# A change to a kernel

A Trainium2 kernel in Tile for eight cores. Each change is traced through the code before it is run; then its result is given, and at the end why.

## The inputs

From the reference program:

~~~python
kernel_name = 'mk_adj_ffn_d2_adj_r2_6b20e5'
~~~

The reference program's inputs, by name, type and shape, before any split over the cores:

~~~text
x: bfloat16 [16, 512, 256]
adj: bfloat16 [16, 512, 512]
L0_gnn_W1: bfloat16 [256, 256]
L0_gnn_b1: bfloat16 [256]
L0_gnn_W2: bfloat16 [256, 256]
L0_gnn_b2: bfloat16 [256]
L0_gnn_W3: bfloat16 [256, 256]
L0_gnn_b3: bfloat16 [256]
L0_ffn_Wr: bfloat16 [8, 256]
L0_ffn_br: bfloat16 [8]
L0_ffn_W1: bfloat16 [8, 256, 512]
L0_ffn_b1: bfloat16 [8, 512]
L0_ffn_W2: bfloat16 [8, 512, 256]
L0_ffn_b2: bfloat16 [8, 256]
L1_gnn_Wp: bfloat16 [8, 256, 32]
L1_gnn_bp: bfloat16 [8, 32]
L1_gnn_C: bfloat16 [8, 32, 32]
L1_ffn_gate_w: bfloat16 [64, 256]
L1_ffn_w1: bfloat16 [64, 256, 128]
L1_ffn_w3: bfloat16 [64, 256, 128]
L1_ffn_w2: bfloat16 [64, 128, 256]
L1_ffn_sw1: bfloat16 [256, 256]
L1_ffn_sw3: bfloat16 [256, 256]
L1_ffn_sw2: bfloat16 [256, 256]
~~~

## The kernel

This version passes the check below. Parts that the changes do not touch are left out, as marked.

~~~python
from contextlib import ExitStack
import concourse.bass as bass
import concourse.tile as tile
from concourse import mybir
from concourse.kernels.custom_comms.mesh import tile_mesh_allgather_device
F32 = mybir.dt.float32
BF16 = mybir.dt.bfloat16
I32 = mybir.dt.int32
ALU = mybir.AluOpType
ACT = mybir.ActivationFunctionType
AX = mybir.AxisListType
GROUPS = [list(range(8))]
MAGIC = 12582912.0
NBLK = 80
NSLOT = 64 * NBLK
UNITS = (4, 2)
DUMP = 100000.0
LAG = 14.0
def input_shard_spec():
    return {}
def kernel(tc, ins, outs):
    nc = tc.nc
    pid = nc.partition_id()
    es = ExitStack()
    with es:
        W = es.enter_context(tc.tile_pool(name="W", bufs=1))
        sb = es.enter_context(tc.tile_pool(name="sb", bufs=2))
        ps = es.enter_context(tc.tile_pool(name="ps", bufs=3, space=bass.MemoryType.PSUM))
        pS = es.enter_context(tc.tile_pool(name="pS", bufs=2, space=bass.MemoryType.PSUM))
        dr = es.enter_context(tc.tile_pool(name="dr", bufs=1, space=bass.MemoryType.DRAM))
        def psf(shape, name):
            return ps.tile(shape, F32, name=name, tag="g")
        def psb(shape, name):
            return ps.tile(shape, BF16, name=name, tag="g")
        xin, adjr = [], []
        for g in range(2):
            xi = W.tile([128, 4, 256], BF16, name=f"xin{g}")
            xin.append(xi)
        for g in range(2):
            ar = sb.tile([128, 4, 512], BF16, name=f"adjr{g}", tag="adjr", bufs=1)
            adjr.append(ar)
        def load_x(g):
            nc.sync.dma_start(
                out=xin[g][:],
                in_=ins["x"][bass.ds(pid + 8 * g, 1), :, :].rearrange("o (t p) d -> p (o t) d", p=128),
            )
        def load_adj(g):
            nc.sync.dma_start(
                out=adjr[g][:],
                in_=ins["adj"][bass.ds(pid + 8 * g, 1), :, :].rearrange("o (t p) d -> p (o t) d", p=128),
            )
        load_x(0)
        load_adj(0)
        gW1 = W.tile([128, 2, 256], BF16, name="gW1")
        gW2 = W.tile([128, 2, 256], BF16, name="gW2")
        gW3 = W.tile([128, 2, 256], BF16, name="gW3")
        rows = W.tile([1, 520], BF16, name="rows")
        brow = W.tile([38, 128], BF16, name="brow")
        b2e = W.tile([8, 256], BF16, name="b2e")
        rin = W.tile([72, 256], BF16, name="rin")
        Wp = W.tile([128, 2, 256], BF16, name="Wp")
        Craw = W.tile([128, 2, 32], BF16, name="Craw")
        s13 = W.tile([128, 2, 2, 256], BF16, name="s13")
        s2 = W.tile([128, 2, 256], BF16, name="s2")
        nc.scalar.dma_start(out=gW1[:], in_=ins["L0_gnn_W1"][:, :].rearrange("(p k) h -> p k h", k=2))
        nc.scalar.dma_start(out=brow[0:2, :], in_=ins["L0_gnn_b1"][:].rearrange("(a b) -> a b", b=128))
        nc.scalar.dma_start(out=brow[2:4, :], in_=ins["L0_gnn_b2"][:].rearrange("(a b) -> a b", b=128))
        nc.scalar.dma_start(out=brow[4:36, :], in_=ins["L0_ffn_b1"][:, :].rearrange("e (a b) -> (e a) b", b=128))
        nc.scalar.dma_start(out=brow[36:38, :], in_=ins["L1_gnn_bp"][:, :].rearrange("(a h) j -> a (h j)", a=2))
        nc.sync.dma_start(out=gW2[:], in_=ins["L0_gnn_W2"][:, :].rearrange("(k p) h -> p k h", k=2))
        nc.sync.dma_start(out=gW3[:], in_=ins["L0_gnn_W3"][:, :].rearrange("(k p) h -> p k h", k=2))
        nc.sync.dma_start(out=rows[:, 0:256], in_=ins["L0_gnn_b3"][:].unsqueeze(0))
        nc.sync.dma_start(out=rin[64:72, :], in_=ins["L0_ffn_Wr"][:, :])
        nc.sync.dma_start(out=rin[0:64, :], in_=ins["L1_ffn_gate_w"][:, :])
        nc.sync.dma_start(out=Craw[:], in_=ins["L1_gnn_C"][:, :, :].rearrange("(a h) j k -> (h j) a k", a=2))
        load_x(1)
        nc.sync.dma_start(out=rows[:, 512:520], in_=ins["L0_ffn_br"][:].unsqueeze(0))
        nc.sync.dma_start(out=b2e[:], in_=ins["L0_ffn_b2"][:, :])
        nc.sync.dma_start(out=rows[:, 256:512], in_=ins["L1_gnn_bp"][:, :].rearrange("h j -> (h j)").unsqueeze(0))
        load_adj(1)
        for k in range(2):
            nc.sync.dma_start(
                out=Wp[:, k, :].rearrange("p (h j) -> p h j", h=8),
                in_=ins["L1_gnn_Wp"][:, :, :].rearrange("h (p k) j -> k p h j", k=2)[k],
            )
        nc.sync.dma_start(out=s13[:, 0], in_=ins["L1_ffn_sw1"][:, :].rearrange("(p k) h -> p k h", k=2))
        nc.sync.dma_start(out=s13[:, 1], in_=ins["L1_ffn_sw3"][:, :].rearrange("(p k) h -> p k h", k=2))
        nc.sync.dma_start(out=s2[:], in_=ins["L1_ffn_sw2"][:, :].rearrange("(k p) d -> p k d", p=128))
        wcat = dr.tile([64, 3, 128, 256], BF16, name="wcat")
        pieces = [(4 * q, w) for q in range(16) for w in range(3)]
        def copy_weights(n):
            for _ in range(n):
                q, w = pieces.pop(0)
                src = ins["L1_ffn_" + ("w1", "w3", "w2")[w]][q : q + 4].rearrange("e a b -> e (a b)")
                last_c[:] = [nc.sync.dma_start(out=wcat[q : q + 4, w].rearrange("e p f -> e (p f)"), in_=src)]
        last_c = []
        copy_weights(16)
        identf = W.tile([128, 128], F32, name="identf")
        nc.gpsimd.memset(identf[:], 0.0)
        nc.gpsimd.affine_select(
            out=identf[:], in_=identf[:], compare_op=ALU.not_equal, fill=1.0, base=0,
            pattern=[[-1, 128]], channel_multiplier=1,
        )
        ident = W.tile([128, 128], BF16, name="ident")
        nc.vector.tensor_copy(out=ident[:], in_=identf[:])
        ones = W.tile([128, 128], BF16, name="ones")
        nc.vector.memset(ones[:], 1.0)
        onesf = W.tile([128, 128], F32, name="onesf")
        nc.gpsimd.memset(onesf[:], 1.0)
        tri = W.tile([128, 128], BF16, name="tri")
# ... lines 111 to 114 left out
        hmask = W.tile([128, 4, 32], BF16, name="hmask")
# ... lines 116 to 123 left out
        iotp = W.tile([NBLK, 1], F32, name="iotp")
        nc.gpsimd.iota(iotp[:], pattern=[[0, 1]], base=0, channel_multiplier=1,
                       allow_small_or_imprecise_dtypes=True)
        rtri = W.tile([128, 8, 8], F32, name="rtri")
# ... lines 128 to 131 left out
        before = W.tile([128, 8], F32, name="before")
        nc.gpsimd.dma_start(out=before[:], in_=rtri[:, bass.ds(pid, 1), :].rearrange("p o r -> p (o r)"))
        iot8 = W.tile([128, 8], F32, name="iot8")
        nc.gpsimd.iota(iot8[:], pattern=[[1, 8]], base=0, channel_multiplier=0, allow_small_or_imprecise_dtypes=True)
        iotd = W.tile([128, 8], F32, name="iotd")
        nc.gpsimd.iota(iotd[:], pattern=[[128, 8]], base=0, channel_multiplier=1,
                       allow_small_or_imprecise_dtypes=True)
        nhalf = W.tile([128, 8], F32, name="nhalf")
        nc.gpsimd.memset(nhalf[:], -0.5)
        ebase = W.tile([128, 8], F32, name="ebase")
        nc.gpsimd.memset(ebase[:], 2.718281828459045)
        zero = W.tile([128, 512], BF16, name="zero")
        nc.vector.memset(zero[:], 0.0)
        scratch = [dr.tile([512 * UNITS[g] + 1024, 256], BF16, name=f"scr{g}") for g in range(2)]
        ybuf = [dr.tile([512 * UNITS[g], 256], BF16, name=f"yb{g}") for g in range(2)]
        scrf = dr.tile([NSLOT + 1024, 256], BF16, name="scrf")
        ybf = dr.tile([NSLOT, 256], BF16, name="ybf")
        def zero_fill(eng, buf, n):
            for i in range(0, n, 2560):
                m = min(2560, n - i)
                eng.dma_start(
                    out=buf[i : i + m, :].rearrange("(a p b) d -> p a (b d)", p=128, b=2),
                    in_=zero[:].unsqueeze(1).broadcast_to([128, m // 256, 512]),
                )
        pb = psb([128, 38], "pb")
        nc.tensor.transpose(pb[:], brow[:], ident[0:38, 0:38])
        bcol = W.tile([128, 38], F32, name="bcol")
        nc.vector.tensor_copy(out=bcol[:], in_=pb[:])
        b1col = W.tile([128, 8, 4], F32, name="b1col")
# ... lines 161 to 164 left out
        rT = W.tile([128, 2, 72], BF16, name="rT")
        nc.vector.tensor_copy(out=rT[:], in_=pr[:])
        Cbd0 = W.tile([128, 2, 4, 32], BF16, name="Cbd0")
# ... lines 168 to 174 left out
        Cbd = W.tile([128, 2, 128], BF16, name="Cbd")
        nc.vector.tensor_copy(out=Cbd[:], in_=pc[:])
        everyc = [W.tile([128, 8, 64], F32, name=f"everyc{g}") for g in range(2)]
        last_pow = []
        left = W.tile([128, 64], F32, name="left")
        def layernorm(x, g, newton=False):
            st = sb.tile([128, 4, 6], F32, name="lnst", tag="lnst")
            mv = sb.tile([128, 4, 2], F32, name="lnmv", tag="lnmv")
# ... lines 183 to 185 left out
            ve = sb.tile([128, 4], F32, name="lnve", tag="lnve")
            nc.vector.tensor_scalar(out=ve[:], in0=mv[:, :, 1], scalar1=1e-5, scalar2=None, op0=ALU.add)
            rs = sb.tile([128, 4], F32, name="lnrs", tag="lnrs")
            if newton:
# ... lines 190 to 194 left out
                for _ in range(3):
                    sq = sb.tile([128, 4], F32, name="lnsq")
# ... lines 197 to 204 left out
            xn = sb.tile([128, 4, 256], BF16, name="xn", tag=f"xn{g}", bufs=1)
# ... lines 206 to 211 left out
        def transp(xn, g, bufs=1):
            xT = sb.tile([128, 2, 512], BF16, name="xT", tag=f"xT{g}", bufs=bufs)
            pt = psb([128, 2, 512], "pt")
            for t in range(4):
                for k in range(2):
                    nc.tensor.transpose(pt[:, k, 128 * t : 128 * t + 128], xn[:, t, k::2], ident[:])
            nc.vector.tensor_copy(out=xT[:], in_=pt[:])
            return xT
        def graph(g):
            adjT = sb.tile([128, 4, 512], BF16, name="adjT", tag=f"adjT{g}", bufs=1)
# ... lines 222 to 233 left out
            x1 = sb.tile([128, 4, 256], F32, name="x1", tag=f"x1{g}", bufs=1)
            for li, (w, bi) in enumerate(((gW1, 0), (gW2, 2), (gW3, None))):
                sup = sb.tile([128, 4, 256], BF16, name="sup", tag=f"sup{g}", bufs=1)
# ... lines 237 to 246 left out
                if li < 2:
                    xT = sb.tile([128, 2, 512], BF16, name="xT", tag=f"xT{g}", bufs=1)
# ... lines 249 to 289 left out
            lg = sb.tile([128, 4, 8], F32, name="lg", tag=f"lg{g}", bufs=1)
            nc.vector.tensor_copy(out=lg[:], in_=pl[:])
            yield
            mx = sb.tile([128, 4, 8], F32, name="mx", tag=f"mx{g}", bufs=1)
            for t in range(4):
                nc.vector.max(out=mx[:, t], in_=lg[:, t])
            comb = sb.tile([128, 4, 8], F32, name="comb", tag=f"comb{g}", bufs=1)
            sel = sb.tile([128, 4, 8], BF16, name="sel")
# ... lines 298 to 305 left out
            act = sb.tile([128, 8], F32, name="act")
            nc.vector.tensor_reduce(out=act[:], in_=pn[:].rearrange("p t e -> p e t"), axis=AX.X, op=ALU.add)
            nc.vector.tensor_scalar(out=act[:], in0=act[:], scalar1=0.0, scalar2=None, op0=ALU.is_gt)
            cum = sb.tile([128, 8], F32, name="cum")
# ... lines 310 to 312 left out
            nact = sb.tile([1, 1], I32, name="nact", tag=f"nact{g}", bufs=1)
            nc.vector.tensor_copy(out=nact[:], in_=cum[0:1, 7:8])
            nc.vector.tensor_tensor(out=cum[:], in0=cum[:], in1=act[:], op=ALU.subtract)
            sel8 = sb.tile([128, 8, 8], F32, name="sel8", tag=f"sel8{g}", bufs=1)
# ... lines 317 to 323 left out
            eid = sb.tile([1, 8, 8], F32, name="eid")
# ... lines 325 to 327 left out
            eidf = sb.tile([1, 8], F32, name="eidf")
            nc.vector.tensor_reduce(out=eidf[:], in_=eid[:], axis=AX.X, op=ALU.add)
            eidi = sb.tile([1, 8], I32, name="eidi", tag=f"eidi{g}", bufs=1)
            nc.vector.tensor_copy(out=eidi[:], in_=eidf[:])
            yield
            df = sb.tile([128, 4, 8], F32, name="df")
# ... lines 334 to 336 left out
            th = sb.tile([128, 4, 8], F32, name="th")
            nc.scalar.activation(out=th[:], in_=df[:], func=ACT.Tanh, scale=0.5)
            dn = sb.tile([128, 4, 8], F32, name="dn")
            nc.vector.tensor_scalar(out=dn[:], in0=th[:], scalar1=1.0, scalar2=None, op0=ALU.add)
            nc.vector.reciprocal(out=dn[:], in_=dn[:])
            ex = sb.tile([128, 4, 8], F32, name="ex")
            nc.vector.tensor_scalar(out=ex[:], in0=dn[:], scalar1=2.0, scalar2=-1.0, op0=ALU.mult, op1=ALU.add)
            sm = sb.tile([128, 4], F32, name="sm")
# ... lines 345 to 351 left out
            combj = sb.tile([128, 8, 4], F32, name="combj", tag=f"combj{g}", bufs=1)
            prod = sb.tile([128, 8, 4, 8], F32, name="prod", bufs=1)
# ... lines 354 to 364 left out
            combT = sb.tile([8, 512], BF16, name="combT", tag=f"combT{g}", bufs=1)
# ... lines 366 to 377 left out
            def experts(js):
                _, ers = nc.values_load_multi_w_load_instructions(
                    eidi[0:1, js[0] : js[0] + len(js)], engines=[mybir.EngineType.SP], min_val=0, max_val=7
                )
                for j, er in zip(js, ers):
                    rare = js[0] > 0
                    ew = sb.tile([128, 2, 1024], BF16, name="ew", tag="ewr" if rare else "ew", bufs=1 if rare else 4)
                    eb = sb.tile([128, 4], F32, name="eb", tag="ebr" if rare else "eb", bufs=1 if rare else 4)
                    nc.sync.dma_start(
                        out=ew[:, 0].rearrange("p (k h) -> p k h", k=2),
                        in_=ins["L0_ffn_W1"][bass.ds(er, 1), :, :].rearrange("o (p k) h -> p (o k) h", k=2),
                    )
                    nc.sync.dma_start(
                        out=ew[:, 1].rearrange("p (k d) -> p k d", k=4),
                        in_=ins["L0_ffn_W2"][bass.ds(er, 1), :, :].rearrange("o (k p) d -> p (o k) d", p=128),
                    )
                    le = nc.sync.dma_start(
                        out=eb[:], in_=b1col[:, bass.ds(er, 1), :].rearrange("p o k -> p (o k)")
                    )
                    wl.append((ew, eb))
                if js[0] == 0:
                    with tc.issue_after(le.ins):
                        copy_weights(16 if g == 0 else len(pieces))
                for j in js:
                    ew, eb = wl[j]
                    hT = [
                        sb.tile([128, 512], BF16, name="hT", tag="hTr" if rare else "hT", bufs=4 if rare else 6)
                        for _ in range(4)
                    ]
                    for ht in range(4):
                        ph = psf([128, 512], "phe" + "ab"[g])
                        for k in range(2):
                            nc.tensor.matmul(
                                ph[:], ew[:, 0, 512 * k + 128 * ht : 512 * k + 128 * ht + 128], xT[:, k],
                                start=(k == 0), stop=(k == 1),
                            )
                        nc.scalar.activation(
                            out=hT[ht][:], in_=ph[:], func=ACT.Gelu, bias=eb[:, ht : ht + 1], scale=1.0
                        )
                        yield
                    for h in range(2):
                        py = psf([128, 2, 256], "py" + "ab"[g])
                        for t in range(2):
                            n = 2 * h + t
                            for ht in range(4):
                                nc.tensor.matmul(
                                    py[:, t], hT[ht][:, 128 * n : 128 * n + 128], ew[:, 1, 256 * ht : 256 * ht + 256],
                                    start=(ht == 0), stop=(ht == 3),
                                )
                        for t in range(2):
                            n = 2 * h + t
                            nc.vector.scalar_tensor_tensor(
                                out=x2[:, n], in0=py[:, t], scalar=combj[:, j, n : n + 1], in1=x2[:, n],
                                op0=ALU.mult, op1=ALU.add,
                            )
                        yield
            wl = []
            yield from experts([0, 1, 2, 3])
            nar = nc.values_load(nact[0:1, 0:1], min_val=1, max_val=8)
            with tc.If(nar > 4):
                with tc.manual_schedule():
                    for j in range(4, 8):
                        for _ in experts([j]):
                            pass
            yield 'ffn'
            xT = transp(layernorm(x2, g, g == 1), g)
            yield
            XpT = sb.tile([128, 2, 512], BF16, name="XpT", bufs=1)
            XcT = sb.tile([128, 2, 512], BF16, name="XcT", bufs=1)
            XpR = sb.tile([128, 4, 256], BF16, name="XpR", bufs=1)
            for a in range(2):
                pp = psf([128, 512], "ppT" + "ab"[g])
                for k in range(2):
                    nc.tensor.matmul(
                        pp[:], Wp[:, k, 128 * a : 128 * a + 128], xT[:, k], start=(k == 0), stop=(k == 1)
                    )
                nc.scalar.activation(
                    out=XpT[:, a], in_=pp[:], func=ACT.Identity, bias=bcol[:, 36 + a : 37 + a], scale=1.0
                )
                pp = psf([128, 512], "pcT" + "ab"[g])
                nc.tensor.matmul(pp[:], Cbd[:, a], XpT[:, a], start=True, stop=True)
                nc.scalar.copy(out=XcT[:, a], in_=pp[:])
                yield
            for h in range(2):
                pp = psf([128, 2, 256], "ppR" + "ab"[g])
                for t in range(2):
                    n = 2 * h + t
                    for k in range(2):
                        nc.tensor.matmul(
                            pp[:, t], xT[:, k, 128 * n : 128 * n + 128], Wp[:, k], start=(k == 0), stop=False
                        )
                    nc.tensor.matmul(pp[:, t], ones[0:1, :], rows[:, 256:512], start=False, stop=True)
                nc.scalar.copy(out=XpR[:, 2 * h : 2 * h + 2], in_=pp[:])
                yield
            x3 = x2
            for a in range(2):
                pav = ps.tile([128, 4, 128], F32, name="pav", bufs=1)
# ... lines 475 to 477 left out
                for mt in range(4):
                    for hp in range(2):
                        pS_ = pS.tile([128, 2, 512], F32, name="pS")
# ... lines 481 to 487 left out
                        sm_ = sb.tile([128, 2, 512], BF16, name="sm_")
# ... lines 489 to 492 left out
                        at = sb.tile([128, 2, 512], BF16, name="at")
                        nc.scalar.activation(out=at[:], in_=sm_[:], func=ACT.Tanh)
                        for hh in range(2):
                            h4 = 2 * hp + hh
                            for n in range(4):
                                nc.tensor.matmul(
                                    pav[:, n, 32 * h4 : 32 * h4 + 32], at[:, hh, 128 * n : 128 * n + 128],
                                    XpR[:, mt, 128 * a + 32 * h4 : 128 * a + 32 * h4 + 32],
                                    start=False, stop=(mt == 3 and h4 == 3 and n == 3),
                                )
                        yield
                nc.vector.scalar_tensor_tensor(
                    out=x3[:, :, 128 * a : 128 * a + 128], in0=pav[:], scalar=0.0,
                    in1=x2[:, :, 128 * a : 128 * a + 128], op0=ALU.max, op1=ALU.add,
                )
            yield 'gnn'
            xn = layernorm(x3, g, g == 1)
            xT = transp(xn, g)
            yield
            pl = psf([128, 4, 64], "pl2" + "ab"[g])
            for t in range(4):
                for k in range(2):
                    nc.tensor.matmul(
                        pl[:, t], xT[:, k, 128 * t : 128 * t + 128], rT[:, k, 0:64], start=(k == 0), stop=(k == 1)
                    )
            lg = sb.tile([128, 4, 64], F32, name="lg2", bufs=1)
            nc.vector.tensor_copy(out=lg[:], in_=pl[:])
            yield
            mx = sb.tile([128, 4, 8], F32, name="mx2", tag=f"mx2{g}", bufs=1)
            for t in range(4):
                nc.vector.max(out=mx[:, t], in_=lg[:, t])
            oh = sb.tile([128, 2, 4, 64], BF16, name="oh", tag=f"oh{g}", bufs=1)
            for k in range(2):
# ... lines 526 to 528 left out
            ohs = sb.tile([128, 4, 64], BF16, name="ohs", tag=f"ohs{g}", bufs=1)
            nc.vector.tensor_tensor(out=ohs[:], in0=oh[:, 0], in1=oh[:, 1], op=ALU.add)
            yield
            pp = psf([128, 5, 64], "pos" + "ab"[g])
            for t in range(4):
                nc.tensor.matmul(pp[:, t], tri[:], ohs[:, t], start=True, stop=(t == 0))
                for u in range(t):
                    nc.tensor.matmul(pp[:, t], ones[:], ohs[:, u], start=False, stop=(u == t - 1))
            for t in range(4):
                nc.tensor.matmul(pp[:, 4], ones[:], ohs[:, t], start=(t == 0), stop=(t == 3))
            pos = sb.tile([128, 5, 64], F32, name="pos", tag=f"pos{g}", bufs=1)
            nc.vector.tensor_copy(out=pos[:], in_=pp[:])
            yield
            tot = pos[:, 4]
            tile_mesh_allgather_device(tc, everyc[g][:], tot, "R p f -> S p R f", replica_groups=GROUPS)
            gsum = sb.tile([128, 8, 64], F32, name="gsum", bufs=1)
            nc.vector.tensor_tensor(
                out=gsum[:], in0=everyc[g][:], in1=before[:].unsqueeze(2).broadcast_to([128, 8, 64]), op=ALU.mult
            )
            goff = sb.tile([128, 64], F32, name="goff", bufs=1)
            nc.vector.tensor_reduce(out=goff[:], in_=gsum[:].rearrange("p r e -> p e r"), axis=AX.X, op=ALU.add)
            nval = sb.tile([128, 64], F32, name="nval", tag=f"nval{g}", bufs=1)
            if g == 0:
                nc.vector.tensor_scalar(
                    out=nval[:], in0=goff[:], scalar1=-1.0, scalar2=512.0, op0=ALU.mult, op1=ALU.add
                )
            else:
                nc.vector.tensor_tensor(out=nval[:], in0=left[:], in1=goff[:], op=ALU.subtract)
            nc.vector.scalar_tensor_tensor(
                out=nval[:], in0=nval[:], scalar=0.0, in1=tot, op0=ALU.max, op1=ALU.min
            )
            nbk = sb.tile([128, 64], F32, name="nbk", tag=f"nbk{g}", bufs=1)
# ... lines 561 to 564 left out
            bend = sb.tile([128, 64], F32, name="bend", tag=f"bend{g}", bufs=1)
# ... lines 566 to 568 left out
            cmp = sb.tile([NBLK, 64], F32, name="cmp", bufs=1)
            nc.vector.tensor_scalar(out=cmp[:], in0=bend[0:NBLK, :], scalar1=iotp[:], scalar2=None, op0=ALU.is_le)
            ebk = sb.tile([NBLK, 1], F32, name="ebk")
            nc.vector.tensor_reduce(out=ebk[:], in_=cmp[:], axis=AX.X, op=ALU.add)
            pe = psf([1, NBLK], "pe" + "ab"[g])
            nc.tensor.matmul(pe[:], ebk[:], identf[0:NBLK, 0:NBLK], start=True, stop=True)
            ebi = sb.tile([1, NBLK], I32, name="ebi", tag=f"ebi{g}", bufs=1)
            nc.vector.tensor_scalar(out=ebi[:], in0=pe[:], scalar1=63.0, scalar2=None, op0=ALU.min)
            yield
            base = sb.tile([128, 64], F32, name="base")
            nc.vector.tensor_tensor(out=base[:], in0=bend[:], in1=nbk[:], op=ALU.subtract)
            nc.vector.tensor_scalar(out=base[:], in0=base[:], scalar1=64.0, scalar2=None, op0=ALU.mult)
            sl = sb.tile([128, 4, 64], F32, name="sl", bufs=1)
            nc.vector.tensor_tensor(
# ... lines 583 to 590 left out
            slk = sb.tile([128, 8], F32, name="slk", tag=f"slk{g}", bufs=1)
            tmp = sb.tile([128, 2, 4, 64], F32, name="tmp", bufs=1)
# ... lines 593 to 599 left out
            def scatter(buf, lim):
                far = sb.tile([128, 8], F32, name="far")
                nc.vector.tensor_scalar(out=far[:], in0=iotd[:], scalar1=float(lim), scalar2=None, op0=ALU.add)
                inn = sb.tile([128, 8], F32, name="inn")
                nc.vector.tensor_scalar(out=inn[:], in0=slk[:], scalar1=float(lim), scalar2=None, op0=ALU.is_lt)
                dst = sb.tile([128, 8], F32, name="dst")
                nc.vector.tensor_tensor(out=dst[:], in0=slk[:], in1=far[:], op=ALU.subtract)
                nc.vector.tensor_tensor(out=dst[:], in0=dst[:], in1=inn[:], op=ALU.mult)
                sli = sb.tile([128, 8], I32, name="sli", tag=f"sli{g}", bufs=1)
                nc.vector.tensor_tensor(out=sli[:], in0=dst[:], in1=far[:], op=ALU.add)
                prev_sc = []
                for k in range(2):
                    for t in range(4):
                        sc = nc.gpsimd.indirect_dma_start(
                            out=buf[:, :],
                            out_offset=bass.IndirectOffsetOnAxis(ap=sli[:, 4 * k + t : 4 * k + t + 1], axis=0),
                            in_=xn[:, t],
                            in_offset=None,
                        )
                        for p in prev_sc:
                            tc.declare_no_dep(sc.ins, p, reason="scatters write distinct slots")
                        prev_sc.append(sc.ins)
                slm = sb.tile([128, 8], I32, name="slm", tag=f"slm{g}", bufs=1)
                nc.vector.tensor_scalar(out=slm[:], in0=slk[:], scalar1=float(lim - 1), scalar2=None, op0=ALU.min)
                return slm
            lim = 512 * UNITS[g]
            slm = scatter(scratch[g], lim)
            if g == 0:
                nc.vector.tensor_reduce(
                    out=left[:], in_=everyc[0][:].rearrange("p r e -> p e r"), axis=AX.X, op=ALU.add
                )
                nc.vector.tensor_scalar(
                    out=left[:], in0=left[:], scalar1=-1.0, scalar2=512.0, op0=ALU.mult, op1=ALU.add
                )
            yield
            hs = sb.tile([128, 2, 512], BF16, name="hs", bufs=1)
            for a in range(2):
                p1 = psf([128, 512], "p1" + "ab"[g])
                p3 = psf([128, 512], "p3" + "ab"[g])
                for w, pp in ((0, p1), (1, p3)):
                    for k in range(2):
                        nc.tensor.matmul(
                            pp[:], s13[:, w, k, 128 * a : 128 * a + 128], xT[:, k], start=(k == 0), stop=(k == 1)
                        )
                swiglu(p1, p3, hs[:, a])
                yield
            for h in range(2):
                py = psf([128, 2, 256], "pys" + "ab"[g])
                for t in range(2):
                    n = 2 * h + t
                    for a in range(2):
                        nc.tensor.matmul(
                            py[:, t], hs[:, a, 128 * n : 128 * n + 128], s2[:, a], start=(a == 0), stop=(a == 1)
                        )
                    nc.vector.scalar_tensor_tensor(
                        out=x3[:, n], in0=py[:, t], scalar=0.5, in1=x3[:, n], op0=ALU.mult, op1=ALU.add
                    )
                    yield
            def load_w(u):
                wov = sb.tile([128, 8, 768], BF16, name="wov", bufs=3)
                for q in range(2):
                    b = 8 * u + 4 * q
                    _, ers = nc.values_load_multi_w_load_instructions(
                        ebi[0:1, b : b + 4], engines=[mybir.EngineType.SP], min_val=0, max_val=63
                    )
                    for j in range(4):
                        last_w.append(
                            nc.sync.dma_start(
                                out=wov[:, 4 * q + j, :].rearrange("p (w f) -> p w f", w=3),
                                in_=wcat[bass.ds(ers[j], 1)].rearrange("o w p f -> p (o w) f"),
                            )
                        )
                return wov
            def load_x(u, src):
                xs = sb.tile([128, 4, 256], BF16, name="xs", bufs=3)
                nc.sync.dma_start(
                    out=xs[:], in_=src[512 * u : 512 * u + 512, :].rearrange("(b p) d -> p b d", p=128)
                )
                return xs
            def hidden(wov, sT):
                p1 = psf([128, 512], "p1" + "ab"[g])
                p3 = psf([128, 512], "p3" + "ab"[g])
                for j in range(8):
                    for w, pp in ((0, p1), (1, p3)):
                        for k in range(2):
                            nc.tensor.matmul(
                                pp[:, 64 * j : 64 * j + 64],
                                wov[:, j, 256 * w + 128 * k : 256 * w + 128 * k + 128],
                                sT[:, k, 64 * j : 64 * j + 64],
                                start=(k == 0), stop=(k == 1),
                            )
                hr = sb.tile([128, 512], BF16, name="hr")
                swiglu(p1, p3, hr[:])
                return hr
            def outrows(u, wov, hr, dst):
                yr = sb.tile([128, 4, 256], BF16, name="yr", bufs=2)
                for h in range(2):
                    py = psf([128, 2, 256], "pyr" + "ab"[g])
                    for t in range(2):
                        for q in range(2):
                            j = 4 * h + 2 * t + q
                            nc.tensor.matmul(
                                py[64 * q : 64 * q + 64, t], hr[:, 64 * j : 64 * j + 64], wov[:, j, 512:768],
                                start=True, stop=True, tile_position=(0, 64 * q),
                            )
                    nc.scalar.copy(out=yr[:, 2 * h : 2 * h + 2], in_=py[:])
                nc.sync.dma_start(
                    out=dst[512 * u : 512 * u + 512, :].rearrange("(b p) d -> p b d", p=128), in_=yr[:]
                )
            def units(n, src, dst):
                ws, xs = [], []
                for u in range(min(n, 2)):
                    ws.append(load_w(u))
                    xs.append(load_x(u, src))
                yield
                sT = transp(xs[0], "s", 2)
                yield
                for u in range(n):
                    if u + 2 < n:
                        ws.append(load_w(u + 2))
                        xs.append(load_x(u + 2, src))
                    hr = hidden(ws[u], sT)
                    yield
                    if u + 1 < n:
                        sT = transp(xs[u + 1], "s", 2)
                        yield
                    outrows(u, ws[u], hr, dst)
                    yield
            ev = sb.tile([128, 4, 2], F32, name="ev", tag=f"ev{g}", bufs=1)
            nc.vector.tensor_scalar(out=ev[:], in0=mx[:, :, 0:2], scalar1=-1.0, scalar2=None, op0=ALU.mult)
            nc.gpsimd.tensor_tensor(
                out=ev[:].rearrange("p a b -> p (a b)"), in0=ebase[:], in1=ev[:].rearrange("p a b -> p (a b)"),
                op=ALU.pow,
            )
            nc.vector.tensor_scalar(out=ev[:], in0=ev[:], scalar1=1.0, scalar2=None, op0=ALU.add)
            nc.vector.reciprocal(out=ev[:], in_=ev[:])
            ssum = sb.tile([128, 4], F32, name="ssum", tag=f"ssum{g}", bufs=1)
            nc.vector.tensor_reduce(out=ssum[:], in_=ev[:], axis=AX.X, op=ALU.add)
            nc.vector.tensor_scalar(out=ssum[:], in0=ssum[:], scalar1=1e-20, scalar2=None, op0=ALU.add)
            nc.vector.reciprocal(out=ssum[:], in_=ssum[:])
            nc.vector.tensor_scalar(out=ssum[:], in0=ssum[:], scalar1=1.25, scalar2=None, op0=ALU.mult)
            wk = sb.tile([128, 2, 4], F32, name="wk", tag=f"wk{g}", bufs=1)
            nc.vector.tensor_scalar(
                out=wk[:].rearrange("p a b -> p (a b)"), in0=slk[:], scalar1=DUMP / 2, scalar2=None, op0=ALU.is_lt
            )
            nc.vector.tensor_tensor(
                out=wk[:], in0=wk[:], in1=ssum[:].unsqueeze(1).broadcast_to([128, 2, 4]), op=ALU.mult
            )
            nc.vector.tensor_tensor(
                out=wk[:], in0=wk[:], in1=ev[:].rearrange("p t k -> p k t"), op=ALU.mult
            )
            yield
            yield from units(UNITS[g], scratch[g], ybuf[g])
            yield
            def combine(idx, src):
                yg = sb.tile([128, 8, 256], BF16, name="yg", bufs=1)
                ot = sb.tile([128, 4, 256], BF16, name="ot", bufs=1)
                for t in range(4):
                    for k in range(2):
                        nc.gpsimd.indirect_dma_start(
                            out=yg[:, 4 * k + t],
                            out_offset=None,
                            in_=src[:, :],
                            in_offset=bass.IndirectOffsetOnAxis(ap=idx[:, 4 * k + t : 4 * k + t + 1], axis=0),
                        )
                    cs = sb.tile([128, 256], F32, name="cs", bufs=1)
                    nc.vector.scalar_tensor_tensor(
                        out=cs[:], in0=yg[:, t], scalar=wk[:, 0, t : t + 1], in1=x3[:, t], op0=ALU.mult, op1=ALU.add
                    )
                    nc.vector.scalar_tensor_tensor(
                        out=ot[:, t], in0=yg[:, 4 + t], scalar=wk[:, 1, t : t + 1], in1=cs[:],
                        op0=ALU.mult, op1=ALU.add,
                    )
                es = []
                for h in range(2):
                    every = sb.tile([128, 8, 2, 256], BF16, name="every", bufs=2)
                    tile_mesh_allgather_device(
                        tc, every[:].rearrange("p r t d -> p r (t d)"),
                        ot[:, 2 * h : 2 * h + 2].rearrange("p t d -> p (t d)"),
                        "R p f -> S p R f", replica_groups=GROUPS,
                    )
                    es.append((g, h, every))
                return es
            def rest():
                zero_fill(nc.sync, scrf, NSLOT)
                idx = scatter(scrf, NSLOT)
                for _ in units(NBLK // 8, scrf, ybf):
                    pass
                for e in combine(idx, ybf):
                    store(*e)
            res[g] = (combine(slm, ybuf[g]), rest)
            yield 'moe'
        def store(g, h, every):
            for t in range(2):
                nc.sync.dma_start(
                    out=outs[0][8 * g : 8 * g + 8, 256 * h + 128 * t : 256 * h + 128 * t + 128, :].rearrange(
                        "r p d -> p r d"
                    ),
                    in_=every[:, :, t],
                )
        def swiglu(p1, p3, out):
            th = sb.tile([128, 512], F32, name="swt")
            nc.scalar.activation(out=th[:], in_=p1[:], func=ACT.Tanh, scale=0.5)
            nc.vector.scalar_tensor_tensor(
                out=th[:], in0=th[:], scalar=1.0, in1=p1[:], op0=ALU.add, op1=ALU.mult
            )
            nc.vector.tensor_tensor(out=out, in0=th[:], in1=p3[:], op=ALU.mult)
        last_w = []
        res = {}
        gens = [graph(0), graph(1)]
        cost = {"gcn": 1.4, "ffn": 0.9, "gnn": 1.3, "moe": 1.6}
        order = ["gcn", "ffn", "gnn", "moe"]
        now, stage = [0.0, LAG], [0, 0]
        ea = None
        last_w.clear()
        while stage[0] < 4 or stage[1] < 4:
            live = [q for q in range(2) if stage[q] < 4]
            q = min(live, key=lambda v: now[v])
            if q == 1 and stage[1] >= 2 and stage[0] == stage[1]:
                q, now[1] = 0, max(now)
            lab = next(gens[q])
            now[q] += cost[order[stage[q]]]
            if lab is not None:
                stage[q] += 1
                if q == 0 and stage[0] == 4:
                    ea, rest_a = res[0]
                    last_w.clear()
            if q == 1 and stage[0] == 4 and ea is not None and last_w and stage[1] == 3 and len(last_w) >= 16:
                with tc.issue_after(last_w[-1].ins):
                    for e in ea:
                        store(*e)
                ea = None
        if ea is not None:
            for e in ea:
                store(*e)
        eb, rest_b = res[1]
        for e in eb:
            store(*e)
        nbs = sb.tile([1, 2, 8], F32, name="nbs", bufs=1)
        run = sb.tile([1, 64], F32, name="run", bufs=1)
        nc.gpsimd.memset(run[:], 512.0)
        for g in range(2):
            nb2 = sb.tile([1, 8, 64], F32, name="nb2", tag="gsum", bufs=1)
            for r in range(8):
                nc.vector.tensor_tensor(out=nb2[:, r], in0=run[:], in1=everyc[g][0:1, r], op=ALU.min)
                nc.vector.tensor_tensor(out=run[:], in0=run[:], in1=nb2[:, r], op=ALU.subtract)
            nc.vector.tensor_scalar(
                out=nb2[:], in0=nb2[:], scalar1=1.0 / 64, scalar2=31.5 / 64, op0=ALU.mult, op1=ALU.add
# ... lines 848 to 850 left out
            nc.vector.tensor_scalar(
                out=nbs[:, g], in0=nbs[:, g], scalar1=float(-8 * UNITS[g]), scalar2=0.0, op0=ALU.add, op1=ALU.max
            )
        nbm = sb.tile([1, 1], F32, name="nbm", bufs=1)
        nc.vector.tensor_reduce(out=nbm[:], in_=nbs[:].rearrange("p g r -> p (g r)"), axis=AX.X, op=ALU.max)
        nbi = sb.tile([1, 1], I32, name="nbi", bufs=1)
        nc.vector.tensor_copy(out=nbi[:], in_=nbm[:])
        nbr = nc.values_load(nbi[0:1, 0:1], min_val=0, max_val=79)
        with tc.If(nbr > 0):
            with tc.manual_schedule():
                rest_a()
                rest_b()
~~~

## The check

Each version is built for the chip and then run in the instruction-level simulator with its race detector on. The run must end, and the outputs must be finite and agree with the reference within bounds. A version can fail by a data race, a semaphore race, a deadlock, NaN or inf, wrong values, a read of memory that it has not written, or a refusal by the build. The simulator fills memory that was never written with NaN and refuses most reads of bytes that still belong to an earlier tile. Tile gives a tile its slot at its first write; tiles of one tag take their slots in the order in which the code first writes them, while other ready work may be reordered; a deadlock over slots is found when the kernel is built.

## Change 1, to the kernel above

~~~diff
--- before.py
+++ after.py
@@ -1,4 +1,5 @@
 from contextlib import ExitStack
+from itertools import chain
 import concourse.bass as bass
 import concourse.tile as tile
 from concourse import mybir
@@ -94,7 +95,6 @@
                 src = ins["L1_ffn_" + ("w1", "w3", "w2")[w]][q : q + 4].rearrange("e a b -> e (a b)")
                 last_c[:] = [nc.sync.dma_start(out=wcat[q : q + 4, w].rearrange("e p f -> e (p f)"), in_=src)]
         last_c = []
-        copy_weights(16)
         identf = W.tile([128, 128], F32, name="identf")
         nc.gpsimd.memset(identf[:], 0.0)
         nc.gpsimd.affine_select(
@@ -540,7 +540,10 @@
             nc.vector.tensor_copy(out=pos[:], in_=pp[:])
             yield
             tot = pos[:, 4]
-            tile_mesh_allgather_device(tc, everyc[g][:], tot, "R p f -> S p R f", replica_groups=GROUPS)
+            tile_mesh_allgather_device(
+                tc, everyc[g][:], tot, "R p f -> S p R f", replica_groups=GROUPS, stream="counts"
+            )
+            yield "m1"
             gsum = sb.tile([128, 8, 64], F32, name="gsum", bufs=1)
             nc.vector.tensor_tensor(
                 out=gsum[:], in0=everyc[g][:], in1=before[:].unsqueeze(2).broadcast_to([128, 8, 64]), op=ALU.mult
@@ -631,30 +634,7 @@
                 nc.vector.tensor_scalar(
                     out=left[:], in0=left[:], scalar1=-1.0, scalar2=512.0, op0=ALU.mult, op1=ALU.add
                 )
-            yield
-            hs = sb.tile([128, 2, 512], BF16, name="hs", bufs=1)
-            for a in range(2):
-                p1 = psf([128, 512], "p1" + "ab"[g])
-                p3 = psf([128, 512], "p3" + "ab"[g])
-                for w, pp in ((0, p1), (1, p3)):
-                    for k in range(2):
-                        nc.tensor.matmul(
-                            pp[:], s13[:, w, k, 128 * a : 128 * a + 128], xT[:, k], start=(k == 0), stop=(k == 1)
-                        )
-                swiglu(p1, p3, hs[:, a])
-                yield
-            for h in range(2):
-                py = psf([128, 2, 256], "pys" + "ab"[g])
-                for t in range(2):
-                    n = 2 * h + t
-                    for a in range(2):
-                        nc.tensor.matmul(
-                            py[:, t], hs[:, a, 128 * n : 128 * n + 128], s2[:, a], start=(a == 0), stop=(a == 1)
-                        )
-                    nc.vector.scalar_tensor_tensor(
-                        out=x3[:, n], in0=py[:, t], scalar=0.5, in1=x3[:, n], op0=ALU.mult, op1=ALU.add
-                    )
-                    yield
+            yield "m2"
             def load_w(u):
                 wov = sb.tile([128, 8, 768], BF16, name="wov", bufs=3)
                 for q in range(2):
@@ -706,24 +686,49 @@
                 nc.sync.dma_start(
                     out=dst[512 * u : 512 * u + 512, :].rearrange("(b p) d -> p b d", p=128), in_=yr[:]
                 )
-            def units(n, src, dst):
-                ws, xs = [], []
-                for u in range(min(n, 2)):
-                    ws.append(load_w(u))
-                    xs.append(load_x(u, src))
-                yield
+            def load(m, n, src):
+                m = min(m, n)
+                return [load_w(u) for u in range(m)], [load_x(u, src) for u in range(m)]
+            def units(n, src, dst, ahead):
+                ws, xs = ahead
+                m = len(ws)
                 sT = transp(xs[0], "s", 2)
                 yield
                 for u in range(n):
-                    if u + 2 < n:
-                        ws.append(load_w(u + 2))
-                        xs.append(load_x(u + 2, src))
                     hr = hidden(ws[u], sT)
                     yield
                     if u + 1 < n:
                         sT = transp(xs[u + 1], "s", 2)
                         yield
                     outrows(u, ws[u], hr, dst)
+                    if u + m < n:
+                        ws.append(load_w(u + m))
+                        xs.append(load_x(u + m, src))
+                    yield
+            ahead = load(3, UNITS[g], scratch[g])
+            yield "ml"
+            hs = sb.tile([128, 2, 512], BF16, name="hs", bufs=1)
+            for a in range(2):
+                p1 = psf([128, 512], "p1" + "ab"[g])
+                p3 = psf([128, 512], "p3" + "ab"[g])
+                for w, pp in ((0, p1), (1, p3)):
+                    for k in range(2):
+                        nc.tensor.matmul(
+                            pp[:], s13[:, w, k, 128 * a : 128 * a + 128], xT[:, k], start=(k == 0), stop=(k == 1)
+                        )
+                swiglu(p1, p3, hs[:, a])
+                yield
+            for h in range(2):
+                py = psf([128, 2, 256], "pys" + "ab"[g])
+                for t in range(2):
+                    n = 2 * h + t
+                    for a in range(2):
+                        nc.tensor.matmul(
+                            py[:, t], hs[:, a, 128 * n : 128 * n + 128], s2[:, a], start=(a == 0), stop=(a == 1)
+                        )
+                    nc.vector.scalar_tensor_tensor(
+                        out=x3[:, n], in0=py[:, t], scalar=0.5, in1=x3[:, n], op0=ALU.mult, op1=ALU.add
+                    )
                     yield
             ev = sb.tile([128, 4, 2], F32, name="ev", tag=f"ev{g}", bufs=1)
             nc.vector.tensor_scalar(out=ev[:], in0=mx[:, :, 0:2], scalar1=-1.0, scalar2=None, op0=ALU.mult)
@@ -748,8 +753,9 @@
             nc.vector.tensor_tensor(
                 out=wk[:], in0=wk[:], in1=ev[:].rearrange("p t k -> p k t"), op=ALU.mult
             )
-            yield
-            yield from units(UNITS[g], scratch[g], ybuf[g])
+            yield "m3"
+            yield from units(UNITS[g], scratch[g], ybuf[g], ahead)
+            yield "m4"
             yield
             def combine(idx, src):
                 yg = sb.tile([128, 8, 256], BF16, name="yg", bufs=1)
@@ -776,19 +782,19 @@
                     tile_mesh_allgather_device(
                         tc, every[:].rearrange("p r t d -> p r (t d)"),
                         ot[:, 2 * h : 2 * h + 2].rearrange("p t d -> p (t d)"),
-                        "R p f -> S p R f", replica_groups=GROUPS,
+                        "R p f -> S p R f", replica_groups=GROUPS, stream="rows",
                     )
                     es.append((g, h, every))
                 return es
             def rest():
                 zero_fill(nc.sync, scrf, NSLOT)
                 idx = scatter(scrf, NSLOT)
-                for _ in units(NBLK // 8, scrf, ybf):
+                for _ in units(NBLK // 8, scrf, ybf, load(2, NBLK // 8, scrf)):
                     pass
                 for e in combine(idx, ybf):
                     store(*e)
             res[g] = (combine(slm, ybuf[g]), rest)
-            yield 'moe'
+            yield "m5"
         def store(g, h, every):
             for t in range(2):
                 nc.sync.dma_start(
@@ -807,31 +813,37 @@
         last_w = []
         res = {}
         gens = [graph(0), graph(1)]
-        cost = {"gcn": 1.4, "ffn": 0.9, "gnn": 1.3, "moe": 1.6}
-        order = ["gcn", "ffn", "gnn", "moe"]
-        now, stage = [0.0, LAG], [0, 0]
-        ea = None
-        last_w.clear()
-        while stage[0] < 4 or stage[1] < 4:
-            live = [q for q in range(2) if stage[q] < 4]
-            q = min(live, key=lambda v: now[v])
-            if q == 1 and stage[1] >= 2 and stage[0] == stage[1]:
-                q, now[1] = 0, max(now)
-            lab = next(gens[q])
-            now[q] += cost[order[stage[q]]]
-            if lab is not None:
-                stage[q] += 1
-                if q == 0 and stage[0] == 4:
-                    ea, rest_a = res[0]
-                    last_w.clear()
-            if q == 1 and stage[0] == 4 and ea is not None and last_w and stage[1] == 3 and len(last_w) >= 16:
-                with tc.issue_after(last_w[-1].ins):
-                    for e in ea:
-                        store(*e)
-                ea = None
-        if ea is not None:
+        def run(q, upto):
+            for lab in gens[q]:
+                if lab == upto:
+                    return
+                yield
+        def merge(a, b, ca, cb, lag=0.0):
+            now, live = [0.0, lag], [a, b]
+            while live:
+                k = min(range(len(live)), key=lambda v: now[v])
+                if next(live[k], "end") == "end":
+                    del live[k], now[k]
+                else:
+                    now[k] += (ca if live[k] is a else cb)
+        def alone(a):
+            for _ in a:
+                pass
+        merge(chain(run(0, "gcn"), run(0, "ffn"), run(0, "gnn")), chain(run(1, "gcn"), run(1, "ffn")), 1.1, 1.1, LAG)
+        alone(run(0, "m1"))
+        alone(run(0, "m2"))
+        alone(run(0, "ml"))
+        merge(run(1, "gnn"), run(0, "m3"), 1.0, 2.5, 5.0)
+        alone(run(1, "m1"))
+        merge(run(1, "m2"), run(0, "m4"), 1.0, 1.0, 1.0)
+        alone(run(1, "ml"))
+        merge(run(0, "m5"), run(1, "m3"), 1.0, 1.0)
+        alone(run(1, "m4"))
+        ea, rest_a = res[0]
+        with tc.issue_after(last_w[-1].ins):
             for e in ea:
                 store(*e)
+        alone(run(1, "m5"))
         eb, rest_b = res[1]
         for e in eb:
             store(*e)
~~~

### Trace

1. The diff, hunk by hunk.
 - The import of `chain`: a Python name only.
 - The first `copy_weights(16)` goes: 48 pieces of `wcat` remain for the two calls in `experts`.
 - The count gather gets `stream="counts"`, followed by `yield "m1"`.
 - The shared-expert block (`hs`, `p1`, `p3`, `pys`) moves behind the unit loads; the label `"m2"` stands in its place.
 - `units` takes `ahead`; `load(3, UNITS[g], scratch[g])` fills the tags `wov` and `xs` (3 slots each), then comes `"ml"`.
 - Labels `"m3"`, `"m4"`, `"m5"` are added; the row gathers get `stream="rows"`; `rest` uses `load(2, ...)`.
 - The driver becomes `run`/`merge`/`alone`. This sets the trace order of the tiles that the two graphs share, among them `g` in PSUM, `ew`, `eb`, `hT`, `every`, `wov`, `xs`.

2. `wcat`. Is every row written before its first read? Graph 0 pops 16 pieces and graph 1 pops `len(pieces)` = 32, so all 48 are traced. Both calls are in the `ffn` part, and the first merge ends with `run(1, "ffn")`. The first `load_w` is in `run(0, "ml")`, after that merge. Closed by that order. No printed line reads `last_c`; the left-out lines cannot be judged on it.

3. The `stream` argument. The body of `tile_mesh_allgather_device` is not printed and the Trainium skill does not say what the argument does. Nothing rests on it here.

4. `wov` and `xs`, 3 slots. Graph 0 has n = 4 and m = 3: u = 0, 1, 2 take slots 0, 1, 2. At u = 0, `load_w(3)` is traced after `outrows(0, ...)`, the last reader of slot 0. At u = 1, 1 + 3 < 4 is false. Graph 1 loads min(3, 2) = 2 in `run(1, "ml")`, after `run(0, "m4")` has traced every reader of graph 0. In `rest`, m = 2 of 10 and the reload follows `outrows`. Both tags close.

5. `every`, 2 slots. Graph 0 writes both in `run(0, "m5")`; the `store(*e)` calls for `ea` are traced before `alone(run(1, "m5"))` takes the slots again. `last_w[-1]` is a load from `run(1, "ml")`, already traced. Closed.

6. `left` is written in `run(0, "m2")` and read by graph 1 in `run(1, "m2")`, later. `hs` (1 slot) is used in `run(0, "m3")` and then in `run(1, "m3")`, which do not overlap. The name `run` is rebound to a tile only after the last generator has finished. Closed.

7. The first merge: how are the two `ffn` parts interleaved? `run` returns on its label without a yield, so `chain` goes straight on, and a step is one unlabelled yield. Both costs are 1.1 and the lag is 14.0. After 12 steps graph 0 stands at 13.2, below 14.0, so it takes a thirteenth step, index 12, and stands at 14.3. Graph 1 then runs index 0 and stands at 15.1. Graph 0 runs 13 (15.4), graph 1 runs 1 (16.2), graph 0 runs 14 (16.5). So graph 1's step k follows directly on graph 0's step k + 12, with a margin of about 0.2 to 0.3, which float rounding does not reach. This takes both graphs to have the same yields in the left-out lines; the printed yields do not depend on `g`.

8. What does an offset of 12 do to `hT`? One expert has four yields in `for ht in range(4)` and two in `for h in range(2)`: six steps. Twelve steps are exactly two experts, so graph 0's expert 2 and graph 1's expert 0 run in phase. The tag is `"hT"` for both graphs, with `bufs=4 if rare else 6`, so 6 slots. The tile gets its slot at its first write, the `nc.scalar.activation(out=hT[ht][:], ...)`. Writing A for graph 0 and B for graph 1, the order in the code is A0, B0, A1, B1, A2, B2, A3, B3.

9. By hand, with the slots of graph 0's expert 1 released: A0 takes the first, B0 the second, A1 the third, B1 the fourth, A2 the fifth, B2 the sixth. A3 needs a seventh.
 Who can release one? A0 is read in `for ht in range(4)` of both `py` blocks. The last read of every A tile is in the h = 1 block, whose sum for each `py[:, t]` also runs over ht = 3. On the in-order tensor queue of this trace, and by data, reaching h = 1's end needs A3 written.
 The B tiles are the same: their last readers come with a group that needs B3, and B3 stands after A3 in the order of the tag.

10. One doubt on step 9: could the readers of A0 all finish without A3 by reordering? For t = 0 and t = 1 of h = 1, the matmuls with ht = 0 precede that with ht = 3 in each sum; but `py` takes a slot of `"g"`, and each sum ends with `stop=(ht == 3)` on A3. Even pulled forward, the t = 1 sum follows the t = 0 sum, which contains A3, in the code of one PSUM tile; the Trainium skill's TensorE page gives matmuls as starting and completing in program order. A release of A0 ahead of A3 would need that order broken within a single tile's writes. The suspicion stands.

11. Did the old driver avoid this? Its `ffn` cost was 0.9, so the lag of 14.0 was 15.56 steps there: graph 1's step k came just after graph 0's step k + 15, and 15 mod 6 = 3. B0 then followed A3, graph 0's group was complete with 4 slots, and it could release. The constant 6 held only for that phase. Weight slots are not the cause: `ew` for graph 1's expert 0 reuses the slot of graph 0's expert 0, which is finished.

12. Weighing. The buffers in steps 2 and 4 to 6 close. The merge at 1.1/1.1 with lag 14.0 puts two four-tile `hT` groups in phase on six slots: each gets three and needs its fourth. This depends on the trace order and not on run-time data, so the build is expected to find the slot cycle before any simulation. The remaining uncertainty is a `g`-dependent yield in a left-out line, which would shift the phase. Forecast: deadlock over `hT`.

Verdict before the run: it deadlocks (chance of passing: 8 in 100).

### Result

The version deadlocked.

~~~text
concourse.bass_interp.DeadlockException: Deadlock detected!
Tile pav_1884 (needed by I-1885, InstMatmult from kernel.py::475) is waiting for a slot of tag 'pav' (without tag= or offset=, a tile's tag is its name) of pool 'ps' (bufs=1); all of that tag's slots are held by pav_1462.
Tile ew_920 (needed by I-922, InstDMACopy from kernel.py::386) is waiting for a slot of tag 'ew' (without tag= or offset=, a tile's tag is its name) of pool 'sb' (bufs=4); all of that tag's slots are held by ew_613, ew_618, ew_910, ew_915.
Tile eb_921 (needed by I-924, InstDMACopy from kernel.py::394) is waiting for a slot of tag 'eb' (without tag= or offset=, a tile's tag is its name) of pool 'sb' (bufs=4); all of that tag's slots are held by eb_614, eb_619, eb_911, eb_916.
Tile hT_868 (needed by I-989, InstActivation from kernel.py::414) is waiting for a slot of tag 'hT' (without tag= or offset=, a tile's tag is its name) of pool 'sb' (bufs=6); all of that tag's slots are held by hT_865, hT_866, hT_867, hT_962, hT_963, hT_964.
Tile pyb_1005 (needed by I-1006, InstMatmult from kernel.py::423) is waiting for a slot of tag 'g' of pool 'ps' (bufs=3); all of that tag's slots are held by phea_986, pheb_990, pya_994.
If the tiles on a line above must be live at the same time, raise bufs= for their tag or give some of them another tag.
Core 0, ins I-923, InstDMACopy from kernel.py::390 deadlocked waiting for instruction I-922, InstDMACopy from kernel.py::386 to start in instruction I-923
Core 0, ins I-927, InstDMACopy from kernel.py::386 deadlocked waiting for instruction I-922, InstDMACopy from kernel.py::386 to start in instruction I-927
Core 0, ins I-927, InstDMACopy from kernel.py::386 deadlocked waiting for instruction I-923, InstDMACopy from kernel.py::390 to start in instruction I-927
Core 0, ins I-928, InstDMACopy from kernel.py::390 deadlocked waiting for instruction I-922, InstDMACopy from kernel.py::386 to start in instruction I-928
[cut]
~~~

## Trying a fix

Steps 8 and 9 found this fault: hT_865 to hT_867 are graph 0's first three tiles, hT_962 to hT_964 graph 1's, and hT_868, needed by I-989, is the seventh. Each graph needs four slots to complete a group; tags by graph supply them whatever the phase.

~~~diff
--- before.py
+++ after.py
@@ -402,5 +402,5 @@
                     ew, eb = wl[j]
                     hT = [
-                        sb.tile([128, 512], BF16, name="hT", tag="hTr" if rare else "hT", bufs=4 if rare else 6)
+                        sb.tile([128, 512], BF16, name="hT", tag=f"hT{g}", bufs=4)
                         for _ in range(4)
                     ]
~~~

Each graph completes a group in its own four slots and reuses them only after its own earlier readers. The rare arm starts after its graph's common experts, so it can share them. The total falls from ten slots to eight. B's third weight load waits for graph 0's expert 2, whose weights are already loaded. The main risk is a second fault hidden behind this one, in the new driver or the gather streams. Chance of passing: 77 in 100.

The patched version passed the check.

The run confirms that one ring of four `hT` slots per graph ends the deadlock, with the driver as change 1 wrote it; the patched version was not run on a chip. The patch cures the fault for the check and adds no trace order. It gives up the two spare slots into which a graph could write ahead, and the rare arm's own tag. Sharing that arm's slots was not tested alone.

## Why change 1 failed

The rule comes from the code's slot counts and from the check's statement that tiles of one tag are first written in code order: a ring shared by two generators must hold every group that is partly written, up to the first group that can finish. Before the change the cost of 0.9 per `ffn` step kept the offset at 15 steps, so graph 0's group for expert 2 was complete before graph 1's first group began. Graph 0's next group began before graph 1's fourth tile, but graph 1 could still get that tile and finish. Change 1's offset of 12 steps is two whole experts, so neither group could get its fourth tile.

On a chip. The build stops while the instructions are being ordered, so no program exists and nothing reaches a chip.

The trace in hindsight. The forecast of a deadlock over `hT` was right, and step 9 decided it. Step 7 says "with a margin of about 0.2 to 0.3": false. Recounted, the gaps alternate between 0.3 (14.3 against 14.0) and 0.8 (15.1 against 14.3). The offset of 12 stands. Step 11 says "The constant 6 held only for that phase": false. By the slot count, six slots hold the open groups at offsets of 1, 2, 3 and 4 modulo 6. At 0 graph 0's fourth tile would be the seventh held, and at 5 graph 1's would be. Steps 7 and 12 left open a `g`-dependent yield in left-out lines; the deadlock came in the predicted phase. Step 10's doubt is settled: no early release came. The trace named no second fault, and the patched version showed none.

To carry over. When a change to step costs or lag re-interleaves two generators sharing one tag, count the offset modulo the steps of one group, and check that the slots hold every partly written group that can be open at once. A tag for each generator removes the dependence on the offset.
